# Layer-norm mean and variance sums: Pool pre-folds the four feature tiles in the QKV and expert stages, with matching schedule changes

A Trainium2 kernel in raw Bass, reviewed for correctness before it was run.

## The reference

~~~python
import numpy as np
import jax
import jax.numpy as jnp
def _softmax(x, axis=-1):
    return jax.nn.softmax(x, axis=axis)
def _gelu(x):
    return jax.nn.gelu(x, approximate=True)
def _silu(x):
    return jax.nn.silu(x)
def _sigmoid(x):
    return jax.nn.sigmoid(x)
def _layernorm(x, axis=-1, eps=1e-05):
    m = jnp.mean(x, axis=axis, keepdims=True)
    v = jnp.var(x, axis=axis, keepdims=True)
    return (x - m) / jnp.sqrt(v + eps)
def _scatter_add(tgt, idx, src, axis=0):
    return tgt.at[idx].add(src)
def _segment_sum(src, seg, n):
    return jax.ops.segment_sum(src, seg, n)
kernel_name = 'mk_prb_d2_jaxref_r4_2d12f4'
def setup_inputs(seed: int=0):
    np.random.seed(seed)
    _w = jnp.asarray
    def _L0_attn_setup():
        import jax, jax.numpy as jnp
        import numpy as np
        HIDDEN = 512
        NUM_HEADS = 16
        HEAD_SIZE = HIDDEN // NUM_HEADS
        SEQ = 512
        BATCH = 2
        def alibi_causal_bias(seq_len: int, num_heads: int) -> jnp.ndarray:
            i = jnp.arange(seq_len)[:, None]
            j = jnp.arange(seq_len)[None, :]
            dist = -(i - j).astype(jnp.float32)
            causal = jnp.where(j > i, -jnp.inf, 0.0)
            base = jnp.where(j > i, 0.0, dist) + causal
            if num_heads <= 8:
                slopes = jnp.asarray([1.0 / 2 ** k for k in range(num_heads)], jnp.float32)
            else:
                slopes = jnp.asarray([1.0 / 2 ** (k / 2) for k in range(num_heads)], jnp.float32)
            return slopes[None, :, None, None] * dist[None, None] * (j <= i)[None, None] + causal[None, None]
        key = jax.random.key(seed)
        ks = jax.random.split(key, 3)
        sd = 1.0 / np.sqrt(HIDDEN)
        return {'x': jax.random.normal(ks[0], (BATCH, SEQ, HIDDEN), jnp.float32), 'Wqkv': jax.random.normal(ks[1], (HIDDEN, 3 * HIDDEN), jnp.float32) * sd, 'bqkv': jnp.zeros((3 * HIDDEN,), jnp.float32), 'Wo': jax.random.normal(ks[2], (HIDDEN, HIDDEN), jnp.float32) * sd, 'bo': jnp.zeros((HIDDEN,), jnp.float32)}
    _L0_attn_in = _L0_attn_setup()
    def _L0_ffn_setup():
        import jax, jax.numpy as jnp
        import numpy as np
        H = 512
        key = jax.random.key(seed)
        ks = jax.random.split(key, 10)
        s = 1.0 / np.sqrt(H)
        x = jax.random.normal(ks[0], (4, 512, H), dtype=jnp.float32)
        Wg = jax.random.uniform(ks[1], (2, H), jnp.float32, -s, s)
        W0a = jax.random.uniform(ks[2], (2 * H, H), jnp.float32, -s, s)
        b0a = jax.random.uniform(ks[3], (2 * H,), jnp.float32, -s, s)
        W0b = jax.random.uniform(ks[4], (H, 2 * H), jnp.float32, -s, s)
        b0b = jax.random.uniform(ks[5], (H,), jnp.float32, -s, s)
        W1a = jax.random.uniform(ks[6], (2 * H, H), jnp.float32, -s, s)
        b1a = jax.random.uniform(ks[7], (2 * H,), jnp.float32, -s, s)
        W1b = jax.random.uniform(ks[8], (H, 2 * H), jnp.float32, -s, s)
        b1b = jax.random.uniform(ks[9], (H,), jnp.float32, -s, s)
        return {'x': x, 'Wg': Wg, 'W0a': W0a, 'b0a': b0a, 'W0b': W0b, 'b0b': b0b, 'W1a': W1a, 'b1a': b1a, 'W1b': W1b, 'b1b': b1b}
    _L0_ffn_in = _L0_ffn_setup()
    def _L1_attn_setup():
        import jax, jax.numpy as jnp
        import numpy as np
        EPS = 1e-05
        CHUNK = 128
        def lightning_attn(q, k, v, ld, chunk=CHUNK):
            b, n, h, d = q.shape
            nc = n // chunk
            idx = jnp.arange(chunk)
            diff = idx[:, None] - idx[None, :]
            mask = diff >= 0
            D = jnp.exp(ld[:, None, None] * jnp.where(mask, diff, 0)) * mask
            q_decay = jnp.exp(ld[None, :] * (idx + 1)[:, None])
            k_decay = jnp.exp(ld[None, :] * (chunk - 1 - idx)[:, None])
            chunk_decay = jnp.exp(ld * chunk)
            qc = jnp.moveaxis(q.reshape(b, nc, chunk, h, d), 1, 0)
            kc = jnp.moveaxis(k.reshape(b, nc, chunk, h, d), 1, 0)
            vc = jnp.moveaxis(v.reshape(b, nc, chunk, h, d), 1, 0)
            def step(S, inp):
                qb, kb, vb = inp
                scores = jnp.einsum('bchd,bshd->bhcs', qb, kb) * D[None]
                o_intra = jnp.einsum('bhcs,bshd->bchd', scores, vb)
                o_inter = jnp.einsum('bchd,bhde->bche', qb, S) * q_decay[None, :, :, None]
                S_new = chunk_decay[None, :, None, None] * S + jnp.einsum('bshd,bshe->bhde', kb * k_decay[None, :, :, None], vb)
                return (S_new, o_intra + o_inter)
            S0 = jnp.zeros((b, h, d, d), dtype=q.dtype)
            S_final, oc = jax.lax.scan(step, S0, (qc, kc, vc))
            out = jnp.moveaxis(oc, 0, 1).reshape(b, n, h, d)
            return (out, S_final)
        def group_rmsnorm_fused_gate(o, gate, w, num_heads):
            b, n, d = o.shape
            hd = d // num_heads
            o = o * jax.nn.sigmoid(gate)
            og = o.reshape(b, n, num_heads, hd)
            og = og * jax.lax.rsqrt(jnp.mean(og * og, axis=-1, keepdims=True) + EPS)
            return og.reshape(b, n, d) * w
        key = jax.random.key(seed)
        ks = jax.random.split(key, 10)
        B, N, D, H = (2, 1024, 512, 16)
        HD = D // H
        s = 1.0 / np.sqrt(D)
        x = jax.random.normal(ks[0], (B, N, D), dtype=jnp.float32)
        log_decay = -jax.random.uniform(ks[1], (H,), dtype=jnp.float32, minval=0.01, maxval=1.0)
        Wq = jax.random.normal(ks[2], (D, D), dtype=jnp.float32) * s
        Wk = jax.random.normal(ks[3], (D, D), dtype=jnp.float32) * s
        Wv = jax.random.normal(ks[4], (D, D), dtype=jnp.float32) * s
        Wo = jax.random.normal(ks[5], (D, D), dtype=jnp.float32) * s
        Wg1 = jax.random.normal(ks[6], (D, HD), dtype=jnp.float32) * s
        Wg2 = jax.random.normal(ks[7], (HD, D), dtype=jnp.float32) / np.sqrt(HD)
        norm_w = jnp.ones((D,), dtype=jnp.float32)
        return {'x': x, 'log_decay': log_decay, 'Wq': Wq, 'Wk': Wk, 'Wv': Wv, 'Wo': Wo, 'Wg1': Wg1, 'Wg2': Wg2, 'norm_w': norm_w}
    _L1_attn_in = _L1_attn_setup()
    def _L1_ffn_setup():
        import jax, jax.numpy as jnp
        import numpy as np
        EPS = 1e-08
        def _quantize(w):
            gamma = jnp.mean(jnp.abs(w))
            return jnp.clip(jnp.round(w / (gamma + EPS)), -1.0, 1.0)
        def _bitlinear(x, w):
            return jnp.matmul(x, _quantize(w).T)
        key = jax.random.key(seed)
        k1, k2, k3, k4 = jax.random.split(key, 4)
        d, h = (512, 1408)
        x = jax.random.normal(k1, (4, 512, d), dtype=jnp.float32)
        w1 = jax.random.normal(k2, (h, d), dtype=jnp.float32)
        w2 = jax.random.normal(k3, (h, d), dtype=jnp.float32)
        w3 = jax.random.normal(k4, (d, h), dtype=jnp.float32)
        return {'x': x, 'w1': w1, 'w2': w2, 'w3': w3}
    _L1_ffn_in = _L1_ffn_setup()
    _d = {'L0_attn_x': _L0_attn_in['x'], 'L0_attn_Wqkv': _L0_attn_in['Wqkv'], 'L0_attn_bqkv': _L0_attn_in['bqkv'], 'L0_attn_Wo': _L0_attn_in['Wo'], 'L0_attn_bo': _L0_attn_in['bo'], 'L0_ffn_Wg': _L0_ffn_in['Wg'], 'L0_ffn_W0a': _L0_ffn_in['W0a'], 'L0_ffn_b0a': _L0_ffn_in['b0a'], 'L0_ffn_W0b': _L0_ffn_in['W0b'], 'L0_ffn_b0b': _L0_ffn_in['b0b'], 'L0_ffn_W1a': _L0_ffn_in['W1a'], 'L0_ffn_b1a': _L0_ffn_in['b1a'], 'L0_ffn_W1b': _L0_ffn_in['W1b'], 'L0_ffn_b1b': _L0_ffn_in['b1b'], 'L1_attn_log_decay': _L1_attn_in['log_decay'], 'L1_attn_Wq': _L1_attn_in['Wq'], 'L1_attn_Wk': _L1_attn_in['Wk'], 'L1_attn_Wv': _L1_attn_in['Wv'], 'L1_attn_Wo': _L1_attn_in['Wo'], 'L1_attn_Wg1': _L1_attn_in['Wg1'], 'L1_attn_Wg2': _L1_attn_in['Wg2'], 'L1_attn_norm_w': _L1_attn_in['norm_w'], 'L1_ffn_w1': _L1_ffn_in['w1'], 'L1_ffn_w2': _L1_ffn_in['w2'], 'L1_ffn_w3': _L1_ffn_in['w3']}
    _x0 = _d['L0_attn_x']
    _d['L0_attn_x'] = jax.random.normal(jax.random.fold_in(jax.random.key(seed), 1), (1, 2048, 512), dtype=_x0.dtype)
    del _x0
    return _d
def reference(L0_attn_x, L0_attn_Wqkv, L0_attn_bqkv, L0_attn_Wo, L0_attn_bo, L0_ffn_Wg, L0_ffn_W0a, L0_ffn_b0a, L0_ffn_W0b, L0_ffn_b0b, L0_ffn_W1a, L0_ffn_b1a, L0_ffn_W1b, L0_ffn_b1b, L1_attn_log_decay, L1_attn_Wq, L1_attn_Wk, L1_attn_Wv, L1_attn_Wo, L1_attn_Wg1, L1_attn_Wg2, L1_attn_norm_w, L1_ffn_w1, L1_ffn_w2, L1_ffn_w3):
    def _L0_attn_ref(x, Wqkv, bqkv, Wo, bo):
        import jax, jax.numpy as jnp
        import numpy as np
        HIDDEN = 512
        NUM_HEADS = 16
        HEAD_SIZE = HIDDEN // NUM_HEADS
        SEQ = 512
        BATCH = 2
        def alibi_causal_bias(seq_len: int, num_heads: int) -> jnp.ndarray:
            i = jnp.arange(seq_len)[:, None]
            j = jnp.arange(seq_len)[None, :]
            dist = -(i - j).astype(jnp.float32)
            causal = jnp.where(j > i, -jnp.inf, 0.0)
            base = jnp.where(j > i, 0.0, dist) + causal
            if num_heads <= 8:
                slopes = jnp.asarray([1.0 / 2 ** k for k in range(num_heads)], jnp.float32)
            else:
                slopes = jnp.asarray([1.0 / 2 ** (k / 2) for k in range(num_heads)], jnp.float32)
            return slopes[None, :, None, None] * dist[None, None] * (j <= i)[None, None] + causal[None, None]
        b, s, h = x.shape
        scale = 1.0 / np.sqrt(HEAD_SIZE)
        qkv = x @ Wqkv + bqkv
        q, k, v = jnp.split(qkv, 3, axis=-1)
        def heads(t):
            return t.reshape(b, s, NUM_HEADS, HEAD_SIZE).transpose(0, 2, 1, 3)
        q, k, v = (heads(q), heads(k), heads(v))
        scores = jnp.einsum('bhid,bhjd->bhij', q, k) * scale
        scores = scores + alibi_causal_bias(s, NUM_HEADS)
        attn = jax.nn.softmax(scores, axis=-1)
        out = jnp.einsum('bhij,bhjd->bhid', attn, v)
        out = out.transpose(0, 2, 1, 3).reshape(b, s, NUM_HEADS * HEAD_SIZE)
        return out @ Wo + bo
    def _L0_ffn_ref(x, Wg, W0a, b0a, W0b, b0b, W1a, b1a, W1b, b1b):
        import jax, jax.numpy as jnp
        import numpy as np
        H = 512
        scores = jax.nn.softmax(jnp.einsum('bsh,eh->bse', x, Wg), axis=-1)
        top_expert = jnp.argmax(scores, axis=-1)
        h0 = jax.nn.gelu(jnp.einsum('bsh,fh->bsf', x, W0a) + b0a, approximate=False)
        out0 = jnp.einsum('bsf,hf->bsh', h0, W0b) + b0b
        h1 = jax.nn.relu(jnp.einsum('bsh,fh->bsf', x, W1a) + b1a)
        out1 = jnp.einsum('bsf,hf->bsh', h1, W1b) + b1b
        mask0 = (top_expert == 0).astype(x.dtype)[..., None]
        return out0 * mask0 + out1 * (1.0 - mask0)
    def _L1_attn_ref(x, log_decay, Wq, Wk, Wv, Wo, Wg1, Wg2, norm_w):
        import jax, jax.numpy as jnp
        import numpy as np
        EPS = 1e-05
        CHUNK = 128
        def lightning_attn(q, k, v, ld, chunk=CHUNK):
            b, n, h, d = q.shape
            nc = n // chunk
            idx = jnp.arange(chunk)
            diff = idx[:, None] - idx[None, :]
            mask = diff >= 0
            D = jnp.exp(ld[:, None, None] * jnp.where(mask, diff, 0)) * mask
            q_decay = jnp.exp(ld[None, :] * (idx + 1)[:, None])
            k_decay = jnp.exp(ld[None, :] * (chunk - 1 - idx)[:, None])
            chunk_decay = jnp.exp(ld * chunk)
            qc = jnp.moveaxis(q.reshape(b, nc, chunk, h, d), 1, 0)
            kc = jnp.moveaxis(k.reshape(b, nc, chunk, h, d), 1, 0)
            vc = jnp.moveaxis(v.reshape(b, nc, chunk, h, d), 1, 0)
            def step(S, inp):
                qb, kb, vb = inp
                scores = jnp.einsum('bchd,bshd->bhcs', qb, kb) * D[None]
                o_intra = jnp.einsum('bhcs,bshd->bchd', scores, vb)
                o_inter = jnp.einsum('bchd,bhde->bche', qb, S) * q_decay[None, :, :, None]
                S_new = chunk_decay[None, :, None, None] * S + jnp.einsum('bshd,bshe->bhde', kb * k_decay[None, :, :, None], vb)
                return (S_new, o_intra + o_inter)
            S0 = jnp.zeros((b, h, d, d), dtype=q.dtype)
            S_final, oc = jax.lax.scan(step, S0, (qc, kc, vc))
            out = jnp.moveaxis(oc, 0, 1).reshape(b, n, h, d)
            return (out, S_final)
        def group_rmsnorm_fused_gate(o, gate, w, num_heads):
            b, n, d = o.shape
            hd = d // num_heads
            o = o * jax.nn.sigmoid(gate)
            og = o.reshape(b, n, num_heads, hd)
            og = og * jax.lax.rsqrt(jnp.mean(og * og, axis=-1, keepdims=True) + EPS)
            return og.reshape(b, n, d) * w
        b, n, d = x.shape
        H = log_decay.shape[0]
        hd = d // H
        q = jax.nn.silu(jnp.einsum('bnd,de->bne', x, Wq).reshape(b, n, H, hd))
        k = jax.nn.silu(jnp.einsum('bnd,de->bne', x, Wk).reshape(b, n, H, hd))
        v = jax.nn.silu(jnp.einsum('bnd,de->bne', x, Wv).reshape(b, n, H, hd))
        o, _ = lightning_attn(q, k, v, log_decay)
        o = o.reshape(b, n, d)
        gate = jnp.einsum('bnk,kd->bnd', jnp.einsum('bnd,dk->bnk', x, Wg1), Wg2)
        o = group_rmsnorm_fused_gate(o, gate, norm_w, H)
        return jnp.einsum('bnd,de->bne', o, Wo)
    def _L1_ffn_ref(x, w1, w2, w3):
        import jax, jax.numpy as jnp
        import numpy as np
        EPS = 1e-08
        def _quantize(w):
            gamma = jnp.mean(jnp.abs(w))
            return jnp.clip(jnp.round(w / (gamma + EPS)), -1.0, 1.0)
        def _bitlinear(x, w):
            return jnp.matmul(x, _quantize(w).T)
        x1 = _bitlinear(x, w1)
        x2 = _bitlinear(x, w2)
        hidden = jax.nn.sigmoid(x1) * x2
        return _bitlinear(hidden, w3)
    x = L0_attn_x
    xn = _layernorm(x, axis=-1)
    x = x + _L0_attn_ref(xn, L0_attn_Wqkv, L0_attn_bqkv, L0_attn_Wo, L0_attn_bo) + _L0_ffn_ref(xn, L0_ffn_Wg, L0_ffn_W0a, L0_ffn_b0a, L0_ffn_W0b, L0_ffn_b0b, L0_ffn_W1a, L0_ffn_b1a, L0_ffn_W1b, L0_ffn_b1b)
    xn = _layernorm(x, axis=-1)
    x = x + _L1_attn_ref(xn, L1_attn_log_decay, L1_attn_Wq, L1_attn_Wk, L1_attn_Wv, L1_attn_Wo, L1_attn_Wg1, L1_attn_Wg2, L1_attn_norm_w) + _L1_ffn_ref(xn, L1_ffn_w1, L1_ffn_w2, L1_ffn_w3)
    return x
_drawn_inputs = setup_inputs
def setup_inputs(seed=0):
    import zlib
    import numpy as np
    out = dict(_drawn_inputs(seed))
    spreads = {'L0_attn_bqkv': (0.0, 0.1), 'L0_attn_bo': (0.0, 0.1), 'L1_attn_norm_w': (1.0, 0.6)}
    factors = {'L0_ffn_b0a': 3.993,
     'L0_ffn_b1a': 3.256,
     'L1_attn_log_decay': 54.142,
     'L1_attn_Wq': 64.0,
     'L1_attn_Wk': 64.0,
     'L1_attn_Wv': 21.368,
     'L1_attn_Wo': 8.0,
     'L1_attn_Wg1': 22.824,
     'L1_attn_Wg2': 23.052}
    for name, (base, spread) in spreads.items():
        noise = np.random.default_rng([zlib.crc32(name.encode()), seed]).standard_normal(out[name].shape)
        drawn = base * np.exp(spread * noise) if base else spread * noise
        out[name] = jnp.asarray(drawn.astype(out[name].dtype))
    for name, factor in factors.items():
        out[name] = (out[name] * factor).astype(out[name].dtype)
    return out
~~~

## The kernel before

This version passed the check below.

Parts that the change does not touch are left out, as marked.

~~~python
from contextlib import ExitStack
import numpy as np
import concourse.bass as bass
from concourse import mybir
F32 = mybir.dt.float32
F32R = mybir.dt.float32r
BF16 = mybir.dt.bfloat16
ALU = mybir.AluOpType
ACT = mybir.ActivationFunctionType
AX = mybir.AxisListType
P = 128
T = 2048
D = 512
KT = D // P
CH = 512
NCH = T // CH
NH = 16
HD = D // NH
HPG = P // HD
TT = CH // P
QT = T // P
FH = 1024
FT = FH // P
GH = 1408
GT = GH // P
LN_EPS = 1e-5
NEG = -1e30
class Stage:
# ... lines 29 to 36 left out
    def sb(self, name, shape, dt=F32):
        return self.stack.enter_context(self.nc.sbuf_tensor(f"{self.name}_{name}", shape, dt))
    def ps(self, name, shape):
        return self.stack.enter_context(self.nc.psum_tensor(f"{self.name}_{name}", shape, F32))
    def sem(self, name):
        self.sems.append(self.nc.alloc_semaphore(f"{self.name}_{name}"))
# ... lines 43 to 53 left out
    pool.wait_ge(sem, value)
    pool.sem_inc(passed, 1)
def chunk_loop(eng):
    with eng.Fori(0, NCH // 2) as r:
        for par in range(2):
            yield r, par, r * 2 + par
def feat(ap):
    return ap.rearrange("(k p) t -> p k t", p=P)
def tok(ap, c):
    return ap[:, :, bass.ds(c * CH, CH)]
class WeightSplit:
    def __init__(self, st, width, pieces, depth=4, stage=None):
        if stage is None:
            stage = [st.sb(f"wstage{i}", [P, width])[:] for i in range(depth)]
        self.pieces, self.stage, self.depth = pieces, stage, len(stage)
        depth = self.depth
        self.loaded = [st.sem(f"w_loaded{i}") for i in range(depth)]
        self.hi_done = st.sem("w_hi_done")
        self.lo_done = st.sem("w_lo_done")
    def load(self, eng, j):
        src, hi, lo = self.pieces[j]
        if j >= self.depth:
            eng.wait_ge(self.lo_done, j - self.depth + 1)
        eng.dma_start(self.stage[j % self.depth][:, 0:src.shape[-1]], src).then_inc(self.loaded[j % self.depth], 16)
    def load_all(self, eng):
        for j in range(len(self.pieces)):
            self.load(eng, j)
    def hi(self, act, j):
        src, hi, lo = self.pieces[j]
        act.wait_ge(self.loaded[j % self.depth], 16 * (j // self.depth + 1))
        act.activation(hi, self.stage[j % self.depth][:, 0:src.shape[-1]], ACT.Copy).then_inc(self.hi_done, 1)
    def hi_all(self, act):
        for j in range(len(self.pieces)):
            self.hi(act, j)
    def lo(self, eng, j):
        src, hi, lo = self.pieces[j]
        eng.wait_ge(self.hi_done, j + 1)
        eng.tensor_tensor(lo, self.stage[j % self.depth][:, 0:src.shape[-1]], hi.bitcast(F32),
                          ALU.subtract).then_inc(self.lo_done, 1)
    def lo_all(self, eng):
# ... lines 94 to 97 left out
class Quantizer:
    WIDTH = GH // 2
    PIECES = D * GH // P // WIDTH
# ... lines 101 to 109 left out
    def run(self, pool):
# ... lines 111 to 116 left out
        def magnitude(out, x):
            step(pool.tensor_scalar(self.above[:], x, 0.0, 2.0, ALU.max, ALU.mult))
            step(pool.tensor_tensor(out, self.above[:], x, ALU.subtract))
        def add(acc, x):
            step(pool.tensor_tensor(acc, acc, x, ALU.add))
        def fold(buf, n):
            while n > 1:
                add(buf[:, 0:n // 2], buf[:, n - n // 2:n])
                n -= n // 2
        def pieces_of(d):
            return d.rearrange("r n -> (r n)").rearrange("(k p n) -> k p n", p=P, n=self.WIDTH)
        def load(src, k):
            pool.dma_start(self.raw[k % 2][:], pieces_of(src)[k]).then_inc(self.loaded[k % 2], 16)
            pieces[k % 2] += 1
        for j, (w_d, q_d, sums_d) in enumerate(self.weights):
            load(w_d, 0)
            load(w_d, 1)
            for k in range(self.PIECES):
                pool.wait_ge(self.loaded[k % 2], pieces[k % 2] * 16)
                if k == 0:
                    magnitude(self.below[:], self.raw[0][:])
# ... lines 138 to 158 left out
            for k in range(self.PIECES):
                n = j * self.PIECES + k
                pool.wait_ge(self.loaded[k % 2], pieces[k % 2] * 16)
                if n:
                    pool.wait_ge(self.made, n)
# ... lines 164 to 173 left out
                if k + 2 < self.PIECES:
                    load(w_d, k + 2)
        pool.wait_ge(self.stored, len(self.weights) * self.PIECES * 16)
def three_passes(pe, out, wh, wl, xh, xl, first, last):
    pe.matmul(out, wh, xh, start=first, stop=False)
    pe.matmul(out, wh, xl, start=False, stop=False)
    return pe.matmul(out, wl, xh, start=False, stop=last)
def rsqrt_newton(dve, chain, out, tmp, root, var, eps):
    chain.link(dve.reciprocal(out, root))
    newton_step(dve, chain, out, tmp, var, eps)
def newton_step(dve, chain, out, tmp, var, eps):
    chain.link(dve.tensor_tensor(tmp, out, out, ALU.mult))
    chain.link(dve.scalar_tensor_tensor(out=tmp, in0=var, scalar=eps, in1=tmp, op0=ALU.add, op1=ALU.mult))
    chain.link(dve.tensor_scalar(tmp, tmp, -0.5, 1.5, ALU.mult, ALU.add))
    chain.link(dve.tensor_tensor(out, out, tmp, ALU.mult))
def normed_qkv_stage(nc, w_d, bqk_d, bv_d, x_d, xh_d, xl_d, qh_d, ql_d, kh_d, kl_d, v_d, alibi):
    NQK, NP = 2 * KT, 2 * KT + TT
    MEAN_AT, CENTER_AT, SQUARE_AT, VAR_AT, ROOT_AT, NORM_AT, LOW_AT = 0, 1, 1, 3, 3, 5, 8
    with Stage(nc, "qkv") as st:
        wh, wl = st.sb("wh", [P, KT, 3 * D], F32R), st.sb("wl", [P, KT, 3 * D], F32R)
        ws = WeightSplit(st, 3 * D, [(w_d[k * P:(k + 1) * P, :], wh[:, k, :], wl[:, k, :]) for k in range(KT)])
        bqk, bv = st.sb("bqk", [P, NQK]), st.sb("bv", [P, D])
        ones, eps = st.sb("ones", [P, P]), st.sb("eps", [P, 1])
        x = [st.sb(f"x{i}", [P, KT, CH]) for i in range(2)]
        xc, sq = st.sb("xc", [P, KT, CH]), st.sb("sq", [P, KT, CH])
        root, inv, tmp = st.sb("root", [P, CH]), st.sb("inv", [P, CH]), st.sb("tmp", [P, CH])
        xh = [st.sb(f"xh{i}", [P, KT, CH], F32R) for i in range(2)]
        xl = [st.sb(f"xl{i}", [P, KT, CH], F32R) for i in range(2)]
        full = st.sb("full", [P, 4, CH])
        hi, lo = st.sb("hi", [P, 4, CH], F32R), st.sb("lo", [P, 4, CH], F32R)
        vb = st.sb("vb", [P, TT, D])
        rounded = st.sb("rounded", [P, T], F32R)
        al_in, al_rounded, al_stored = st.sem("al_in"), st.sem("al_rounded"), st.sem("al_stored")
        acc = st.ps("acc", [P, 4, CH])
        mean, var = st.ps("mean", [P, 2, CH]), st.ps("var", [P, 2, CH])
        b_in, ones_set = st.sem("b_in"), st.sem("ones_set")
        x_in = [st.sem(f"x_in{i}") for i in range(2)]
        mean_ready, centered, squared = st.sem("mean_ready"), st.sem("centered"), st.sem("squared")
        var_ready, root_ready, newton = st.sem("var_ready"), st.sem("root_ready"), st.sem("newton")
        normed, xh_ready, xl_ready = st.sem("normed"), st.sem("xh_ready"), st.sem("xl_ready")
        made, taken = st.sem("made"), st.sem("taken")
# ... lines 215 to 219 left out
        LINKS = 5
        @block.sync
        def _(sp):
            def load_x(c):
                if c >= 2:
                    sp.wait_ge(centered, c - 1)
                sp.dma_start(x[c % 2][:], tok(feat(x_d), c)).then_inc(x_in[c % 2], 16)
            load_x(0)
            sp.dma_start(bqk[:], bqk_d).then_inc(b_in, 16)
# ... lines 229 to 231 left out
            for c in range(NCH):
                sp.wait_ge(xl_ready, c + 1)
                for dst, src in ((xh_d, xh), (xl_d, xl)):
                    sp.dma_start(tok(feat(dst), c), src[c % 2][:].bitcast(F32)).then_inc(xn_stored[c % 2], 16)
                if c + 2 < NCH:
                    load_x(c + 2)
                for m in range(NQK):
                    sp.wait_ge(lo_ready, c * NQK + m + 1)
                    f = slice(m % KT * P, (m % KT + 1) * P)
                    for dst, src in ((qh_d, hi), (ql_d, lo)) if m < KT else ((kh_d, hi), (kl_d, lo)):
                        sp.dma_start(dst[f, c * CH:(c + 1) * CH], src[:, m % 4, :].bitcast(F32)
                                     ).then_inc(qk_stored[m % 4], 16)
                sp.wait_ge(taken, (c + 1) * NP)
                sp.dma_start(v_d[c * CH:(c + 1) * CH, :].rearrange("(t p) d -> p t d", p=P), vb[:]).then_inc(v_stored, 16)
            for sem, n in [(xn_stored[i], NCH // 2 * 2) for i in range(2)] + [
                    (qk_stored[i], NCH * 2 * NQK // 4) for i in range(4)] + [(v_stored, NCH)]:
                sp.wait_ge(sem, n * 16)
        @block.tensor
        def _(pe):
            def mean_of(c):
                pe.wait_ge(x_in[c % 2], (c // 2 + 1) * 16)
                for k in range(KT):
                    last = pe.matmul(mean[:, c % 2, :], ones[:], x[c % 2][:, k, :], start=k == 0, stop=k == KT - 1)
                last.then_inc(mean_ready, 1)
            def var_of(c):
                pe.wait_ge(squared, c + 1)
                for k in range(KT):
                    last = pe.matmul(var[:, c % 2, :], ones[:], sq[:, k, :], start=k == 0, stop=k == KT - 1)
                last.then_inc(var_ready, 1)
            pe.wait_ge(ones_set, 2)
            mean_of(0)
            var_of(0)
            ws.wait(pe)
            for c in range(NCH):
                pe.wait_ge(xl_ready, c + 1)
                for m in range(NP):
                    n = c * NP + m
                    if n >= 4:
                        pe.wait_ge(taken, n - 3)
                    for k in range(KT):
                        edge = (k == 0, k == KT - 1)
                        if m < NQK:
                            s = slice(m * P, (m + 1) * P)
                            last = three_passes(pe, acc[:, m % 4, :], wh[:, k, s], wl[:, k, s],
# ... lines 276 to 280 left out
                    last.then_inc(made, 1)
                    if c + 1 < NCH and m == MEAN_AT:
                        mean_of(c + 1)
                    if c + 1 < NCH and m == VAR_AT:
                        var_of(c + 1)
        @block.scalar
        def _(act):
            def square(c):
                act.wait_ge(centered, c + 1)
                if c:
                    act.wait_ge(var_ready, c)
                act.activation(sq[:], xc[:], ACT.Square).then_inc(squared, 1)
            def take_root(c):
                act.wait_ge(var_ready, c + 1)
                if c:
                    act.wait_ge(normed, c)
                act.activation(root[:], var[:, c % 2, :], ACT.Sqrt, bias=eps[:, 0:1]).then_inc(root_ready, 1)
            def xn_high(c):
                act.wait_ge(normed, c + 1)
# ... lines 300 to 326 left out
        def _(dve):
            def center(c):
                dve.wait_ge(mean_ready, c + 1)
                if c:
                    dve.wait_ge(xl_ready, c)
# ... lines 332 to 344 left out
            def low(n):
                dve.wait_ge(hi_ready, n + 1)
                dve.tensor_tensor(lo[:, n % 4, :], full[:, n % 4, :], hi[:, n % 4, :].bitcast(F32),
                                  ALU.subtract).then_inc(lo_ready, 1)
            dve.memset(ones[:], 1.0 / D).then_inc(ones_set, 1)
            dve.memset(eps[:], LN_EPS).then_inc(ones_set, 1)
            center(0)
# ... lines 352 to 356 left out
            for c in range(NCH):
                for m in range(NP):
                    dve.wait_ge(made, c * NP + m + 1)
                    if m < NQK:
# ... lines 361 to 363 left out
                        dve.tensor_scalar(full[:, m % 4, :], acc[:, m % 4, :], bqk[:, m:m + 1],
                                          float(HD) ** -0.5 if m < KT else 1.0,
                                          ALU.add, ALU.mult).then_inc(taken, 1)
                        if m:
                            low(n - 1)
                    else:
                        t = m - NQK
                        if t == 0:
                            low(c * NQK + NQK - 1)
                            if c:
                                dve.wait_ge(v_stored, c * 16)
                        dve.tensor_tensor(vb[:, t, :], acc[:, m % 4, :], bv[:], ALU.add).then_inc(taken, 1)
                    if c + 1 < NCH:
                        if m == CENTER_AT:
                            center(c + 1)
                        if m == NORM_AT:
                            normalize(c + 1)
                        if m == LOW_AT:
                            xn_low(c + 1)
        @block.gpsimd
        def _(pool):
            ws.lo(pool, 0)
            ws.lo(pool, 1)
            for j, (src, dst) in enumerate(alibi):
                rows = rounded[0:src.shape[0], :]
                pool.dma_start(rows.bitcast(F32), src).then_inc(al_in, 16)
                pool.wait_ge(al_in, 16 * j + 16)
                pool.tensor_copy(rows, rows.bitcast(F32)).then_inc(al_rounded, 1)
                pool.wait_ge(al_rounded, j + 1)
                pool.dma_start(dst, rows.bitcast(F32)).then_inc(al_stored, 16)
                pool.wait_ge(al_stored, 16 * j + 16)
QROWS, SROWS, KROWS = 3 * HD, 3 * HD + 4, 3 * HD + 6
MAIN = [(c, kt) for c in range(NCH) for kt in range(TT * (c + 1))]
UNITS = [(t, g) for t in range(QT) for g in range(t // TT + 1)]
NS = len(MAIN)
FIRST_UNIT_STEP, LAST_UNIT_STEP = 9, 34
UNITS_AT = [[u for u in range(NS) if FIRST_UNIT_STEP + u * (LAST_UNIT_STEP - FIRST_UNIT_STEP) // NS == s]
            for s in range(NS)]
ROW_STEP = LAST_UNIT_STEP + 1
def main_span(c, kt):
    off = max(kt - TT * c, 0) * P
    return off, min(off, CH - 2 * P)
def unit_span(t, g):
    width = CH if g < t // TT else (t % TT + 1) * P
    return width, max(width, 2 * P)
def attention_stage(nc, cst_d, aq_d, ak_d, qh_d, ql_d, kh_d, kl_d, v_d, att_d, sum_d, ahead, ternary):
    with Stage(nc, "att") as st:
# ... lines 411 to 434 left out
        NPAIR = NH // 2
        LOADS = 2 * (2 * (3 + 1) + 3 + 1)
        MAX_LINKS = NCH + 2
# ... lines 438 to 446 left out
        def _(sp):
# ... lines 448 to 476 left out
            def max_rows(p, par, r):
                sp.wait_ge(rows_ready, p + 1)
                for h in range(2):
                    for part in range(2):
                        src = rows[(part * 2 + h) * QT:(part * 2 + h + 1) * QT, :]
                        dst = qs[par][h][SROWS + part:SROWS + part + 1, :].rearrange("a (t q) -> a t q", q=P)
                        sp.dma_start(dst.bitcast(F32), src.bitcast(F32)).then_inc(row_in[par], 16)
            load(0, 0)
            max_rows(0, 0, 0)
# ... lines 486 to 590 left out
        def _(dve):
# ... lines 592 to 597 left out
            def finish_max(p):
# ... lines 599 to 607 left out
                dve.wait_ge(rows_made, p + 2)
                dve.tensor_copy(rows[:], unit[0:2 * 2 * QT, 0, 0:P]).then_inc(rows_ready, 1)
            def body(p, par, r, more):
                for s, (c, kt) in enumerate(MAIN):
# ... lines 612 to 658 left out
def expert_stage(nc, name, expert, act_fn, w, split, wg_d, bias_d, xh_d, xl_d, resid_d, out_d,
                 att_d=None, sum_d=None, inv_d=None, zh_d=None, zl_d=None):
    proj, norm = att_d is not None, zh_d is not None
    wah, wal, wbh, wbl = w.wah, w.wal, w.wbh, w.wbl
    MEAN_AT, CENTER_AT, SQUARE_AT, VAR_AT, ROOT_AT, INVERT_AT = 1, 2, 3, 3, 5, 5
    BIAS_AT, RESID_AT, SPLIT_AT = 3, 4, 6
    with Stage(nc, name) as st:
        if proj:
            woh, wol = w.woh, w.wol
            at = [st.sb(f"at{i}", [P, KT, CH]) for i in range(2)]
            ath, atl = st.sb("ath", [P, KT, CH], F32R), st.sb("atl", [P, KT, CH], F32R)
            inv = st.sb("inv", [P, KT, CH])
            sums = st.sb("sums", [P, NH * T // P])
            sum_in, inverted, inv_out = st.sem("sum_in"), st.sem("inverted"), st.sem("inv_out")
            inv_in, at_normed = st.sem("inv_in"), st.sem("at_normed")
            by_rows = [d.rearrange("h (a b) -> (h a) b", b=NH * T // P) for d in (sum_d, inv_d)]
        if split:
            ws = WeightSplit(st, FH, w.pieces)
        if norm:
            ones, eps = st.sb("ones", [P, P]), st.sb("eps", [P, 1])
            yc, sq = st.sb("yc", [P, KT, CH]), st.sb("sq", [P, KT, CH])
            zh, zl = st.sb("zh", [P, KT, CH], F32R), st.sb("zl", [P, KT, CH], F32R)
            root, rinv, tmp = st.sb("root", [P, CH]), st.sb("rinv", [P, CH]), st.sb("tmp", [P, CH])
            stat = st.ps("stat", [P, CH])
            ones_set, mean_ready, centered = st.sem("ones_set"), st.sem("mean_ready"), st.sem("centered")
            squared, var_ready, root_ready = st.sem("squared"), st.sem("var_ready"), st.sem("root_ready")
            newton, normed = st.sem("newton"), st.sem("normed")
            zh_ready, zl_ready, z_stored = st.sem("zh_ready"), st.sem("zl_ready"), st.sem("z_stored")
            LINKS = 5
        wg = st.sb("wg", [P, 2, KT])
        wd = st.sb("wd", [P, KT])
        wdw = st.sb("wdw", [P, KT, P])
        wdh, wdl = st.sb("wdh", [P, KT, P], F32R), st.sb("wdl", [P, KT, P], F32R)
        bias = st.sb("bias", [P, FT + 2 * KT])
        xh = [st.sb(f"xh{i}", [P, KT, CH], F32R) for i in range(2)]
        xl = [st.sb(f"xl{i}", [P, KT, CH], F32R) for i in range(2)]
        resid = st.sb("resid", [P, KT, CH])
        mask = st.sb("mask", [P, CH])
        hid = st.sb("hid", [P, 2, CH])
# ... lines 698 to 701 left out
        s_in, gate_w = st.sem("s_in"), st.sem("gate_w")
        x_in = [st.sem(f"x_in{i}") for i in range(2)]
        at_in, r_in = [st.sem(f"at_in{i}") for i in range(2)], st.sem("r_in")
        gated, masks = st.sem("gated"), st.sem("masks")
# ... lines 706 to 712 left out
        LEAD = 2 * FT
        def scale(eng, c):
            eng.wait_ge(newton, (c + 1) * LINKS)
            eng.wait_ge(squared, c + 1)
            eng.tensor_tensor(yc[:], yc[:], rinv[:].rearrange("p (a t) -> p a t", a=1).to_broadcast([P, KT, CH]),
                              ALU.mult).then_inc(normed, 1)
# ... lines 719 to 724 left out
        def _(sp):
# ... lines 726 to 732 left out
            for r, par, c in chunks(sp):
                sp.wait_ge(downed, c * FT + FT)
                sp.dma_start(xh[par][:].bitcast(F32), tok(feat(xh_d), c)).then_inc(x_in[par], 16)
                sp.dma_start(xl[par][:].bitcast(F32), tok(feat(xl_d), c)).then_inc(x_in[par], 16)
                if split and c == 0:
                    for j in range(KT, len(w.pieces)):
                        ws.load(sp, j)
                if proj:
                    sp.wait_ge(at_lo, c + 1)
                    sp.dma_start(at[par][:], tok(feat(att_d), c)).then_inc(at_in[par], 16)
                    sp.wait_ge(inv_out, 16)
                    sp.wait_ge(at_normed, c + 1)
                    for h in range(NH):
                        s = slice(h % HPG * HD, (h % HPG + 1) * HD)
                        sp.dma_start(inv[s, h // HPG, :], inv_d[h:h + 1, bass.ds(c * CH, CH)].to_broadcast([HD, CH])
                                     ).then_inc(inv_in, 16)
                sp.wait_ge(resided, c + 1)
                sp.dma_start(resid[:], tok(feat(resid_d), c)).then_inc(r_in, 16)
        @block.tensor
        def _(pe):
            def mean_of(c):
                pe.wait_ge(added, c + 2)
                for k in range(KT):
                    last = pe.matmul(stat[:], ones[:], y[:, k, :], start=k == 0, stop=k == KT - 1)
                last.then_inc(mean_ready, 1)
            def var_of(c):
                pe.wait_ge(squared, c + 1)
                for k in range(KT):
                    last = pe.matmul(stat[:], ones[:], sq[:, k, :], start=k == 0, stop=k == KT - 1)
                last.then_inc(var_ready, 1)
            pe.sem_inc(downed, LEAD)
            if proj:
                pe.sem_inc(at_used, 1)
            if norm:
                pe.wait_ge(ones_set, 2)
            pe.wait_ge(gate_w, 4)
            if split:
                ws.wait(pe, KT)
            for r, par, c in chunks(pe):
                def up_product(f):
                    pe.wait_ge(activated, c * FT + f + 1)
                    for k in range(KT):
                        s = slice(f * P, (f + 1) * P)
                        last = three_passes(pe, up[:, f % 2, :], wah[:, k, s], wal[:, k, s],
                                            xh[par][:, k, :], xl[par][:, k, :], k == 0, k == KT - 1)
                    last.then_inc(upped, 1)
                def down_product(f):
# ... lines 780 to 786 left out
                    last.then_inc(downed, 1)
                pe.wait_ge(x_in[par], r * 32 + 32)
                pe.wait_ge(masks, c + 1)
                for k in range(KT):
# ... lines 791 to 794 left out
                up_product(1)
                pe.wait_ge(added, c + 1)
                for f in range(FT):
                    down_product(f)
# ... lines 799 to 816 left out
        def _(act):
            def square(c):
                act.wait_ge(centered, c + 1)
                act.activation(sq[:], yc[:], ACT.Square).then_inc(squared, 1)
            def take_root(c):
                act.wait_ge(var_ready, c + 1)
                act.activation(root[:], stat[:], ACT.Sqrt, bias=eps[:, 0:1]).then_inc(root_ready, 1)
            def z_high(c):
                act.wait_ge(normed, c + 1)
# ... lines 826 to 838 left out
            for r, par, c in chunks(act):
# ... lines 840 to 861 left out
                if proj:
                    act.wait_ge(added, c + 2)
                    act.dma_start(tok(feat(out_d), c), y[:]).then_inc(stored, 16)
            if norm:
# ... lines 866 to 869 left out
        def _(dve):
            def center(c):
                dve.wait_ge(mean_ready, c + 1)
                if c:
                    dve.wait_ge(zl_ready, c)
# ... lines 875 to 891 left out
            if norm:
                dve.memset(ones[:], 1.0 / D).then_inc(ones_set, 1)
                dve.memset(eps[:], LN_EPS).then_inc(ones_set, 1)
            if proj:
# ... lines 896 to 906 left out
            for r, par, c in chunks(dve):
# ... lines 908 to 916 left out
                for f in range(FT):
# ... lines 918 to 926 left out
                    if f == BIAS_AT:
# ... lines 928 to 933 left out
                        for m in range(KT):
                            dve.tensor_scalar(y[:, m, :], mask[:], bias[:, FT + m:FT + m + 1],
                                              bias[:, FT + KT + m:FT + KT + m + 1], ALU.mult, ALU.add).then_inc(biased, 1)
                    if f == RESID_AT:
                        dve.wait_ge(r_in, c * 16 + 16)
                        dve.wait_ge(biased, c * KT + 2 * KT)
                        dve.tensor_tensor(y[:], y[:], resid[:], ALU.add).then_inc(resided, 1)
                    if norm and c and f == INVERT_AT:
                        chain = invert(c - 1)
                    if norm and c and f == INVERT_AT + 1:
                        refine(chain)
                dve.wait_ge(resided, c + 2)
                dve.wait_ge(downed, c * FT + FT + LEAD)
                if proj:
                    dve.wait_ge(at_used, c + 2)
                dve.tensor_tensor(y[:], y[:], down[:], ALU.add).then_inc(added, 1)
            if norm:
                center(NCH - 1)
                refine(invert(NCH - 1))
                scale(dve, NCH - 1)
                dve.wait_ge(z_stored, (NCH - 1) * 32)
                z_low(dve, NCH - 1)
        @block.gpsimd
        def _(pool):
            def z_rest(c):
                scale(pool, c)
                z_low(pool, c)
                z_store(c)
            def z_store(c):
                pool.wait_ge(zl_ready, c + 1)
                pool.dma_start(tok(feat(zh_d), c), zh[:].bitcast(F32)).then_inc(z_stored, 16)
                pool.dma_start(tok(feat(zl_d), c), zl[:].bitcast(F32)).then_inc(z_stored, 16)
            pool.sem_inc(biased, KT)
            if proj:
                pool.sem_inc(at_normed, 1)
                for r, par, c in chunks(pool):
                    wait_alone(pool, at_in[par], r * 16 + 16, passed)
                    wait_alone(pool, inv_in, (c + 1) * NH * 16, passed)
                    pool.tensor_tensor(at[par][:], at[par][:], inv[:], ALU.mult).then_inc(at_normed, 1)
                pool.wait_ge(stored, NCH * 16 + 16)
                return
            pool.sem_inc(y_free, 1)
            if split:
                ws.lo_all(pool)
            for r, par, c in chunks(pool):
                if norm and c:
                    z_rest(c - 1)
                wait_alone(pool, added, c + 2, passed)
                pool.dma_start(tok(feat(out_d), c), y[:]).then_inc(stored, 16)
                pool.wait_ge(stored, c * 16 + 16)
                if norm and c:
                    pool.wait_ge(z_stored, c * 32)
                pool.sem_inc(y_free, 1)
            if norm:
                z_store(NCH - 1)
                pool.wait_ge(z_stored, NCH * 32)
def glu_stage(nc, w1_d, w2_d, w3_d, xh_d, xl_d, resid_d, out_d):
    LOAD = 3
    with Stage(nc, "glu") as st:
        w1, w2 = st.sb("w1", [P, KT, GH], F32R), st.sb("w2", [P, KT, GH], F32R)
        w3 = st.sb("w3", [P, GT, D], F32R)
        xh = [st.sb(f"xh{i}", [P, KT, CH], F32R) for i in range(2)]
        xl = [st.sb(f"xl{i}", [P, KT, CH], F32R) for i in range(2)]
        resid, y = st.sb("resid", [P, KT, CH]), st.sb("y", [P, KT, CH])
        sig, hid = st.sb("sig", [P, 2, CH]), st.sb("hid", [P, 2, CH])
        hh, hl = st.sb("hh", [P, 2, CH], F32R), st.sb("hl", [P, 2, CH], F32R)
        u1, u2, down = st.ps("u1", [P, 2, CH]), st.ps("u2", [P, 2, CH]), st.ps("down", [P, KT, CH])
        edges = [0, 2] + list(range(2 + LOAD, GT, LOAD)) + [GT]
        loads = [range(a, b) for a, b in zip(edges[:-1], edges[1:])]
        load_of = {f: i for i, fs in enumerate(loads) for f in fs}
        up_in, down_in = [st.sem(f"up_in{i}") for i in range(len(loads))], [st.sem(f"down_in{i}") for i in range(len(loads))]
        x_in, r_in = [st.sem(f"x_in{i}") for i in range(2)], st.sem("r_in")
        upped, sig_ready, hid_ready = st.sem("upped"), st.sem("sig_ready"), st.sem("hid_ready")
        hi_ready, lo_ready, downed = st.sem("hi_ready"), st.sem("lo_ready"), st.sem("downed")
        added, y_ready, stored, y_free = st.sem("added"), st.sem("y_ready"), st.sem("stored"), st.sem("y_free")
        passed = st.sem("passed")
        block = st.block()
        LEAD = 2 * GT
# ... lines 1012 to 1018 left out
        def _(sp):
            load_weights(sp, 0)
            for r, par, c in chunk_loop(sp):
                sp.wait_ge(downed, c * GT + GT)
                sp.dma_start(xh[par][:].bitcast(F32), tok(feat(xh_d), c)).then_inc(x_in[par], 16)
                sp.dma_start(xl[par][:].bitcast(F32), tok(feat(xl_d), c)).then_inc(x_in[par], 16)
                sp.wait_ge(y_ready, c + 1)
                sp.dma_start(resid[:], tok(feat(resid_d), c)).then_inc(r_in, 16)
        @block.tensor
        def _(pe):
            pe.sem_inc(downed, LEAD)
            for r, par, c in chunk_loop(pe):
# ... lines 1031 to 1040 left out
                def down_product(f):
# ... lines 1042 to 1048 left out
                    last.then_inc(downed, 1)
                pe.wait_ge(x_in[par], r * 32 + 32)
                up_product(0)
                up_product(1)
                pe.wait_ge(added, c + 1)
                for f in range(GT):
                    down_product(f)
# ... lines 1056 to 1058 left out
        def _(act):
            act.wait_ge(x_in[0], 32)
            for i in range(1, len(loads)):
                load_weights(act, i)
# ... lines 1063 to 1075 left out
        def _(dve):
# ... lines 1077 to 1080 left out
            for r, par, c in chunk_loop(dve):
# ... lines 1082 to 1094 left out
                dve.wait_ge(downed, c * GT + GT + LEAD)
                dve.tensor_tensor(y[:], resid[:], down[:], ALU.add).then_inc(added, 1)
                dve.wait_ge(added, c + 2)
                dve.sem_inc(y_ready, 1)
        @block.gpsimd
        def _(pool):
            pool.sem_inc(y_free, 1)
            for r, par, c in chunk_loop(pool):
                wait_alone(pool, added, c + 2, passed)
                pool.dma_start(tok(feat(out_d), c), y[:]).then_inc(stored, 16)
                pool.wait_ge(stored, c * 16 + 16)
                pool.sem_inc(y_free, 1)
NI = TT * KT
BANKS = 3
class Ring:
    READER = {"q": "act", "k": "act", "v": "act", "gk": "act", "gate": "act",
# ... lines 1111 to 1128 left out
def lightning_stage(nc, cst_d, w_d, wg1_d, wg2_d, decay_p_d, decay_f_d, norm_w_d, xh_d, xl_d, resid_d, out_d):
    with Stage(nc, "lin") as st:
        NC = 4 * P + HD + KT * P + P + 1
# ... lines 1132 to 1176 left out
        LINKS = 5
# ... lines 1178 to 1187 left out
        def _(sp):
            for dst, src in ((cst, cst_d), (ld_p, decay_p_d), (ld_f, decay_f_d), (nw, norm_w_d)):
                sp.dma_start(dst[:], src).then_inc(s_in, 16)
            for j in range(KT):
                ws.load(sp, j)
            sp.wait_ge(zeroed, 1)
            sp.dma_start(g2[0:HD, :], wg2_d).then_inc(g2_in, 16)
            for c in range(NCH):
                if c:
                    sp.wait_ge(made, rg.made("gk", c - 1))
                sp.dma_start(xh[:].bitcast(F32), tok(feat(xh_d), c)).then_inc(x_in, 16)
                sp.dma_start(xl[:].bitcast(F32), tok(feat(xl_d), c)).then_inc(x_in, 16)
                if c == 0:
                    for j in range(KT, len(ws.pieces)):
# ... lines 1202 to 1212 left out
        def _(pe):
# ... lines 1214 to 1227 left out
            def mean_squares(c):
                pe.wait_ge(squared, c + 1)
                pe.wait_ge(fresh_ready, (c + 1) * NI)
                for g in range(KT):
# ... lines 1232 to 1234 left out
            def spread_inverses(c):
                pe.wait_ge(newton, (c + 1) * LINKS)
                for g in range(KT):
                    pe.matmul(slot("spread", c, g), spread[:, g * P:(g + 1) * P], inv[:], start=True,
                              stop=True).then_inc(made, 1)
            def output(c):
                ws.wait(pe)
# ... lines 1242 to 1248 left out
            def score(c, i):
                t, g = divmod(i, KT)
                pe.wait_ge(qblk_ready, c * NI + i + 1)
                pe.matmul(slot("score", c, i), kt_[:, g, t * P:(t + 1) * P],
                          qblk[:, t % 2, g].rearrange("p h c -> p (h c)"), start=True, stop=True).then_inc(made, 1)
            def attend(c, i):
                t, g = divmod(i, KT)
# ... lines 1256 to 1275 left out
                pe.matmul(upd[:, 0:P], kd[:, g, t, :], v[:, t, g * P:(g + 1) * P], start=True,
                          stop=True).then_inc(updated, 1)
            pe.wait_ge(s_in, 4 * 16)
            pe.wait_ge(g2_in, 16)
            pe.wait_ge(zeroed, 5)
            for c in range(NCH):
                pe.wait_ge(x_in, c * 32 + 32)
                ws.wait(pe, KT)
                for m in range(KT):
# ... lines 1285 to 1302 left out
                for g in range(KT):
                    out = slot("gate", c, g)
                    if g == 0:
                        wait_taken(pe, "gk", c)
                    pe.matmul(out, g2[:, g * P:(g + 1) * P], gk[:], start=True, stop=True).then_inc(made, 1)
                for g in range(KT):
                    out = slot("turn", c, g)
# ... lines 1310 to 1323 left out
        def _(act):
            def take(dst, fn, kind, c, n=0):
                act.activation(dst, arrived(act, kind, c, n), fn).then_inc(taken["act"], 1)
            def square(c):
                act.wait_ge(gated, c + 1)
                act.activation(sq[:], og[:], ACT.Square).then_inc(squared, 1)
            def take_root(c):
                act.wait_ge(ms_made, c + 1)
# ... lines 1332 to 1384 left out
        def _(dve):
# ... lines 1386 to 1418 left out
            def advance(c, i):
# ... lines 1420 to 1426 left out
                dve.scalar_tensor_tensor(out=state[:, g, :], in0=state[:, g, :], scalar=c_decay[:, g:g + 1],
                                         in1=fresh[:], op0=ALU.mult, op1=ALU.add).then_inc(state_ready, 1)
            dve.memset(g2[:], 0.0).then_inc(zeroed, 1)
            dve.memset(g1h[:].bitcast(F32), 0.0).then_inc(zeroed, 1)
# ... lines 1431 to 1501 left out
def build(nc, i, out):
    def dram(name, shape):
        return nc.dram_tensor(name, shape, F32).ap()
# ... lines 1505 to 1527 left out
def kernel(**inputs):
# ... lines 1529 to 1553 left out
    for name, v in arrays.items():
        given[f"in_{name}"] = _np.ascontiguousarray(v)
        aps[name] = nc.dram_tensor(f"in_{name}", v.shape, _mybir.dt.from_np(v.dtype), kind="ExternalInput").ap()
    out = nc.dram_tensor("out", (D, T), F32, kind="ExternalOutput").ap()
# ... lines 1558 to 1561 left out
~~~

## The change

The mean and variance of each layer norm were formed by four fp32 matmuls against a matrix of ones, one per feature tile. Pool now adds the four tiles into one with two `tensor_tensor` adds (`fold_tiles`), so TensorE needs a single ones-matmul per statistic. The QKV schedule constants move later to leave Pool time for the folds, and the ALiBi rounding is spread between the chunks on Pool. The expert stage that produces the second norm gets the same treatment.

~~~diff
--- before.py
+++ after.py
@@ -65,10 +65,9 @@
     def __init__(self, st, width, pieces, depth=4, stage=None):
         if stage is None:
             stage = [st.sb(f"wstage{i}", [P, width])[:] for i in range(depth)]
         self.pieces, self.stage, self.depth = pieces, stage, len(stage)
-        depth = self.depth
-        self.loaded = [st.sem(f"w_loaded{i}") for i in range(depth)]
+        self.loaded = [st.sem(f"w_loaded{i}") for i in range(self.depth)]
         self.hi_done = st.sem("w_hi_done")
         self.lo_done = st.sem("w_lo_done")
     def load(self, eng, j):
         src, hi, lo = self.pieces[j]
@@ -185,18 +184,23 @@
     chain.link(dve.tensor_tensor(tmp, out, out, ALU.mult))
     chain.link(dve.scalar_tensor_tensor(out=tmp, in0=var, scalar=eps, in1=tmp, op0=ALU.add, op1=ALU.mult))
     chain.link(dve.tensor_scalar(tmp, tmp, -0.5, 1.5, ALU.mult, ALU.add))
     chain.link(dve.tensor_tensor(out, out, tmp, ALU.mult))
+def fold_tiles(pool, fold, tiles, folded, n):
+    pool.tensor_tensor(fold[:], tiles[:, 0:2, :], tiles[:, 2:4, :], ALU.add).then_inc(folded, 1)
+    pool.wait_ge(folded, 2 * n + 1)
+    pool.tensor_tensor(fold[:, 0, :], fold[:, 0, :], fold[:, 1, :], ALU.add).then_inc(folded, 1)
 def normed_qkv_stage(nc, w_d, bqk_d, bv_d, x_d, xh_d, xl_d, qh_d, ql_d, kh_d, kl_d, v_d, alibi):
     NQK, NP = 2 * KT, 2 * KT + TT
-    MEAN_AT, CENTER_AT, SQUARE_AT, VAR_AT, ROOT_AT, NORM_AT, LOW_AT = 0, 1, 1, 3, 3, 5, 8
+    MEAN_AT, CENTER_AT, SQUARE_AT, VAR_AT, ROOT_AT, NORM_AT, LOW_AT = 0, 1, 1, 5, 5, 6, 9
     with Stage(nc, "qkv") as st:
         wh, wl = st.sb("wh", [P, KT, 3 * D], F32R), st.sb("wl", [P, KT, 3 * D], F32R)
         ws = WeightSplit(st, 3 * D, [(w_d[k * P:(k + 1) * P, :], wh[:, k, :], wl[:, k, :]) for k in range(KT)])
         bqk, bv = st.sb("bqk", [P, NQK]), st.sb("bv", [P, D])
         ones, eps = st.sb("ones", [P, P]), st.sb("eps", [P, 1])
         x = [st.sb(f"x{i}", [P, KT, CH]) for i in range(2)]
         xc, sq = st.sb("xc", [P, KT, CH]), st.sb("sq", [P, KT, CH])
+        fold, folded = st.sb("fold", [P, 2, CH]), st.sem("folded")
         root, inv, tmp = st.sb("root", [P, CH]), st.sb("inv", [P, CH]), st.sb("tmp", [P, CH])
         xh = [st.sb(f"xh{i}", [P, KT, CH], F32R) for i in range(2)]
         xl = [st.sb(f"xl{i}", [P, KT, CH], F32R) for i in range(2)]
         full = st.sb("full", [P, 4, CH])
@@ -248,17 +252,13 @@
                 sp.wait_ge(sem, n * 16)
         @block.tensor
         def _(pe):
             def mean_of(c):
-                pe.wait_ge(x_in[c % 2], (c // 2 + 1) * 16)
-                for k in range(KT):
-                    last = pe.matmul(mean[:, c % 2, :], ones[:], x[c % 2][:, k, :], start=k == 0, stop=k == KT - 1)
-                last.then_inc(mean_ready, 1)
+                pe.wait_ge(folded, 4 * c + 2)
+                pe.matmul(mean[:, c % 2, :], ones[:], fold[:, 0, :], start=True, stop=True).then_inc(mean_ready, 1)
             def var_of(c):
-                pe.wait_ge(squared, c + 1)
-                for k in range(KT):
-                    last = pe.matmul(var[:, c % 2, :], ones[:], sq[:, k, :], start=k == 0, stop=k == KT - 1)
-                last.then_inc(var_ready, 1)
+                pe.wait_ge(folded, 4 * c + 4)
+                pe.matmul(var[:, c % 2, :], ones[:], fold[:, 0, :], start=True, stop=True).then_inc(var_ready, 1)
             pe.wait_ge(ones_set, 2)
             mean_of(0)
             var_of(0)
             ws.wait(pe)
@@ -381,18 +381,32 @@
                         if m == LOW_AT:
                             xn_low(c + 1)
         @block.gpsimd
         def _(pool):
+            def fold_x(c):
+                pool.wait_ge(x_in[c % 2], (c // 2 + 1) * 16)
+                if c:
+                    pool.wait_ge(var_ready, c)
+                fold_tiles(pool, fold, x[c % 2], folded, 2 * c)
+            def fold_squares(c):
+                pool.wait_ge(squared, c + 1)
+                pool.wait_ge(mean_ready, c + 1)
+                fold_tiles(pool, fold, sq, folded, 2 * c + 1)
+            fold_x(0)
+            fold_squares(0)
             ws.lo(pool, 0)
             ws.lo(pool, 1)
-            for j, (src, dst) in enumerate(alibi):
-                rows = rounded[0:src.shape[0], :]
-                pool.dma_start(rows.bitcast(F32), src).then_inc(al_in, 16)
-                pool.wait_ge(al_in, 16 * j + 16)
-                pool.tensor_copy(rows, rows.bitcast(F32)).then_inc(al_rounded, 1)
-                pool.wait_ge(al_rounded, j + 1)
-                pool.dma_start(dst, rows.bitcast(F32)).then_inc(al_stored, 16)
-                pool.wait_ge(al_stored, 16 * j + 16)
+            for c in range(1, NCH):
+                fold_x(c)
+                fold_squares(c)
+                for j, (src, dst) in list(enumerate(alibi))[c - 1:c]:
+                    rows = rounded[0:src.shape[0], :]
+                    pool.dma_start(rows.bitcast(F32), src).then_inc(al_in, 16)
+                    pool.wait_ge(al_in, 16 * j + 16)
+                    pool.tensor_copy(rows, rows.bitcast(F32)).then_inc(al_rounded, 1)
+                    pool.wait_ge(al_rounded, j + 1)
+                    pool.dma_start(dst, rows.bitcast(F32)).then_inc(al_stored, 16)
+                    pool.wait_ge(al_stored, 16 * j + 16)
 QROWS, SROWS, KROWS = 3 * HD, 3 * HD + 4, 3 * HD + 6
 MAIN = [(c, kt) for c in range(NCH) for kt in range(TT * (c + 1))]
 UNITS = [(t, g) for t in range(QT) for g in range(t // TT + 1)]
 NS = len(MAIN)
@@ -678,8 +692,9 @@
             ones, eps = st.sb("ones", [P, P]), st.sb("eps", [P, 1])
             yc, sq = st.sb("yc", [P, KT, CH]), st.sb("sq", [P, KT, CH])
             zh, zl = st.sb("zh", [P, KT, CH], F32R), st.sb("zl", [P, KT, CH], F32R)
             root, rinv, tmp = st.sb("root", [P, CH]), st.sb("rinv", [P, CH]), st.sb("tmp", [P, CH])
+            fold, folded = st.sb("fold", [P, 2, CH]), st.sem("folded")
             stat = st.ps("stat", [P, CH])
             ones_set, mean_ready, centered = st.sem("ones_set"), st.sem("mean_ready"), st.sem("centered")
             squared, var_ready, root_ready = st.sem("squared"), st.sem("var_ready"), st.sem("root_ready")
             newton, normed = st.sem("newton"), st.sem("normed")
@@ -750,17 +765,13 @@
                 sp.dma_start(resid[:], tok(feat(resid_d), c)).then_inc(r_in, 16)
         @block.tensor
         def _(pe):
             def mean_of(c):
-                pe.wait_ge(added, c + 2)
-                for k in range(KT):
-                    last = pe.matmul(stat[:], ones[:], y[:, k, :], start=k == 0, stop=k == KT - 1)
-                last.then_inc(mean_ready, 1)
+                pe.wait_ge(folded, 4 * c + 2)
+                pe.matmul(stat[:], ones[:], fold[:, 0, :], start=True, stop=True).then_inc(mean_ready, 1)
             def var_of(c):
-                pe.wait_ge(squared, c + 1)
-                for k in range(KT):
-                    last = pe.matmul(stat[:], ones[:], sq[:, k, :], start=k == 0, stop=k == KT - 1)
-                last.then_inc(var_ready, 1)
+                pe.wait_ge(folded, 4 * c + 4)
+                pe.matmul(stat[:], ones[:], fold[:, 0, :], start=True, stop=True).then_inc(var_ready, 1)
             pe.sem_inc(downed, LEAD)
             if proj:
                 pe.sem_inc(at_used, 1)
             if norm:
@@ -954,8 +965,16 @@
                 dve.wait_ge(z_stored, (NCH - 1) * 32)
                 z_low(dve, NCH - 1)
         @block.gpsimd
         def _(pool):
+            def fold_y(c):
+                if c:
+                    pool.wait_ge(var_ready, c)
+                fold_tiles(pool, fold, y, folded, 2 * c)
+            def fold_squares(c):
+                pool.wait_ge(squared, c + 1)
+                pool.wait_ge(mean_ready, c + 1)
+                fold_tiles(pool, fold, sq, folded, 2 * c + 1)
             def z_rest(c):
                 scale(pool, c)
                 z_low(pool, c)
                 z_store(c)
@@ -976,16 +995,20 @@
             if split:
                 ws.lo_all(pool)
             for r, par, c in chunks(pool):
                 if norm and c:
+                    fold_squares(c - 1)
                     z_rest(c - 1)
                 wait_alone(pool, added, c + 2, passed)
+                if norm:
+                    fold_y(c)
                 pool.dma_start(tok(feat(out_d), c), y[:]).then_inc(stored, 16)
                 pool.wait_ge(stored, c * 16 + 16)
                 if norm and c:
                     pool.wait_ge(z_stored, c * 32)
                 pool.sem_inc(y_free, 1)
             if norm:
+                fold_squares(NCH - 1)
                 z_store(NCH - 1)
                 pool.wait_ge(z_stored, NCH * 32)
 def glu_stage(nc, w1_d, w2_d, w3_d, xh_d, xl_d, resid_d, out_d):
     LOAD = 3
~~~

## The check

The check is the build for the chip, then a run in the instruction-level simulator with its race detector on. The run must end, and the outputs must be finite and agree with the reference within bounds. The ways it can end:

A. it passes
B. a data race: two accesses to the same memory (SBUF, PSUM or DRAM) that nothing orders, a PSUM bank conflict among them
C. a semaphore race: a wait that different increments can meet, or an increment or clear that is not ordered with a wait and can change what the wait sees
D. deadlock or hang: instructions wait on each other for ever, whether the build finds the cycle, the simulator stops, or the run times out
E. NaN or inf turns up in an output or on the way
F. wrong values: finite, but they differ from the reference by more than the check allows
G. a read of memory that was never written or still holds another tile's data, or an access out of bounds
H. the build refuses the kernel: no space, an operand or instruction that the hardware rules do not allow, or a check of the builder such as low-precision accumulation
I. the chip stops the program with an error

## The review, before the run

**`folded` counts.** Each `fold_tiles` call increments twice. With `n = 2 * c` the inner wait is `2 * n + 1 = 4c+1` and the fold ends at 4c+2. With `n = 2 * c + 1` the inner wait is 4c+3 and the fold ends at 4c+4. PE waits for `4 * c + 2` in `mean_of` and `4 * c + 4` in `var_of`, which match. Four chunks end at 16. Only Pool increments the semaphore. The inner wait also covers the read-after-write on `fold` between the two adds.

**Reuse of `fold`.** Pool writes it and PE reads `fold[:, 0, :]`. The squares fold waits `mean_ready, c + 1`. The next tile fold waits `var_ready, c`, which is the count after `var_of(c-1)`. Both overwrites follow the PE read.

**`x` in QKV.** `load_x(c)` waits `centered, c - 1`. That follows `center(c-2)`, then `mean_ready`, then `folded`, so Pool's read of the same buffer has finished. PE no longer sees `x_in` directly; PE and DVE inherit it through `folded` and `mean_ready`.

**`sq`.** In QKV, `square(c)` waits `var_ready, c`, which follows Pool's read of the previous squares. The expert `square` has no such wait. However, `center(c)` waits `zl_ready, c`, which lies behind newton, root and `var_ready`, so this is also closed.

**`y` in the expert stage.** `fold_y` follows `wait_alone(pool, added, c + 2, passed)`. Its only read of `y` completes at the inner `folded` wait, before `pool.sem_inc(y_free, 1)`. The store and `center` only read `y`.

**`stat` bank.** `mean_of(c)` dropped its direct `added, c + 2` wait. It still gets that order through Pool: `added`, then `fold_y`, then `folded`. DVE's newton read of the previous variance comes before `added` in DVE order. `var_of` follows `squared`, which follows `centered`, so the mean has been read before it is overwritten.

**Cycles, QKV.**
- At start: `x_in`, folded 2, mean, center, square, folded 4, var. Pool runs `ws.lo` only behind its two folds in its own order. The weight halves need only `hi_done`, and PE needs them only after `var_of(0)`.
- Steady state: PE issues `mean_of` after m=0, DVE centers at m=1, ACT squares at m=1, PE takes the variance after m=5, ACT takes the root at m=5, DVE normalizes at m=6. DVE's `low(5)` needs only ACT's fifth high part, which precedes the root.
- `LOW_AT` = 9 is inside `NP` = 12.

**Cycles, expert.** In chunk c, PE reaches `mean_of(c-1)` at f=1, which needs `fold_y(c-1)` from Pool's previous trip. That trip waits only on work from chunk c-1. At f=3 `var_of(c-1)` needs `fold_squares(c-1)`, which Pool places before `z_rest(c-1)`. The reverse order would have blocked on newton. The tail runs `fold_squares(NCH - 1)` before the last `z_store`. The `proj` branch returns early and never touches the folds.

**ALiBi slices.** `[c - 1:c]` for c = 1..3 covers j = 0, 1, 2. The attention stage takes `aq_d` and `ak_d`, so two entries are expected and both are handled. A fourth would be dropped.

**Space.** `fold` costs 4 KiB per partition. The visible QKV buffers come to about 188 KiB with it, and the norm expert stage to about 195 KiB if it splits weights. The Trainium skill's SBUF page gives about 208 KiB usable. No PSUM is added.

**Numerics and shapes.** Only the fp32 addition order changes. `[P, 2, CH]` slices match, all of `fold` is written before it is read, and Pool touches SBUF only. The `WeightSplit` edit is equivalent.

**Least trusted place.** The ACT loop in QKV is not shown. If `xn_high` were tied to a moved constant such that it fell outside `NQK` = 8, DVE would wait for ever at `xn_low`. The old `LOW_AT` of 8 suggests that it runs by the end of that loop, which would still be early enough.

Chances: A 88%, B 3%, C 1%, D 3%, E 0.5%, F 1.5%, G 1%, H 1.5%, I 0.5%.

Forecast: A

## The result

The version passed the check.

## Which parts matter

Each of these was run through the same check:

- the change without its part at lines 252 to 394 (from `pe.wait_ge(x_in[c % 2], (c // 2 + 1) * 16)`) of the kernel before: passed the check

## Why

The version passed, so no access, count or cycle that the check looks at is broken. The riskiest places hold as follows.

**`fold` in the QKV stage.** One buffer carries both sums. Pool writes all of it in the first add of `fold_tiles`, and PE reads `fold[:, 0, :]`.

- The tile fold of chunk c waits `pool.wait_ge(var_ready, c)`, so `var_of(c-1)` has read its sum. For chunks 2 and 3 nothing else orders the two: `x_in` can arrive early, and the ALiBi copies wait on their own semaphores. For chunk 1 `ws.lo` stands between and waits `hi_done`, whose place in ACT's stream is not shown. Without this line Pool could overwrite `fold` under the matmul (not run).
- The squares fold waits `mean_ready, c + 1`. That order also follows from `squared`, because `square` waits `centered` and `center` waits `mean_ready`. The explicit line states what the chain already gives.

**`fold` in the expert stage.** There `fold_y(c)` comes after `z_rest(c - 1)`. Its `scale` waits `newton`, which lies behind the previous variance, so `var_ready, c` is backed by that chain.

**Counts.** A call adds two to `folded`. Over one chunk the values are 4c+1 and 4c+2 for the mean, then 4c+3 and 4c+4 for the squares. They match `2 * n + 1` inside the helper and the two PE waits. Passing `c` for `n` would make the inner wait too low after the first call, and the second add could start before the first had finished (not run).

**Release of `x` and `y`.** Within `fold_tiles` the tile buffer is read only by the first add, and the inner wait on `folded` confirms that add.

- For `y` this comes before `pool.sem_inc(y_free, 1)` in Pool order.
- For `x`, `load_x` waits `centered`, which follows `mean_ready` and so follows `folded`.

**Order on Pool in the expert stage.** `fold_squares(c - 1)` stands before `z_rest(c - 1)`. If the two were swapped, Pool would stop first in `scale`, at `eng.wait_ge(newton, (c + 1) * LINKS)`. Newton needs the root, the root needs `var_ready`, and `var_of` needs the fold that stands later in Pool's own stream. That would be a hang (not run). The tail keeps the same order: `fold_squares(NCH - 1)` precedes `z_store(NCH - 1)`.

**`stat`.** The mean and the variance share this bank. `mean_of(c)` no longer waits `added` directly, but Pool does, in the `wait_alone` just before `fold_y(c)`, and `folded` passes the order on.

**Numbers.** Four accumulating matmuls became two fp32 adds and one matmul with `start=True, stop=True`. The sum is over the same 512 features in another order.

**The run with a part left out.** It restores the QKV statistic matmuls and the old Pool code, and keeps the new schedule constants, the unused `fold` in QKV and the whole expert part. It passed. So the expert part stands without the QKV folds, and the later `VAR_AT`, `ROOT_AT`, `NORM_AT` and `LOW_AT` are legal with the old matmuls as well. It does not single out any line as needed.

**Not settled.** No run drops one wait, so the claims about slips rest on reading the code. The length of `alibi` is not printed: `[c - 1:c]` covers three entries, and the pass suggests that no needed entry was dropped. No timing is shown, so any gain in speed is open.

## On a chip

The pass says nothing about speed: the Trainium skill's SBUF page says that a VectorE instruction with two SBUF inputs contends for the shared ports with a GpSimd instruction that reads SBUF, so the new Pool adds and DVE's own `tensor_tensor` work may block each other. That affects time and not values. No run on a chip is shown.

## The review in hindsight

The forecast was right. The deciding steps were the count table for `folded` (4c+1 to 4c+4 against the PE waits), the two-way ordering of `fold`, and the observation that `fold_squares(c-1)` stands before `z_rest(c-1)`, since "The reverse order would have blocked on newton."

One step is loose. The review wrote "DVE's `low(5)` needs only ACT's fifth high part, which precedes the root." The helper waits `dve.wait_ge(hi_ready, n + 1)`, so index 5 needs the sixth high part. That this part precedes the root depends on the ACT loop, which is left out, and was stated as fact. The review did name that loop as its least trusted place.

The review also did not separate the waits that carry the order alone, such as `var_ready, c` in the QKV `fold_x` for chunks 2 and 3, from those that a chain already implies, such as `mean_ready` in `fold_squares`. This does not change the forecast.

## What to carry to other kernels

When a step of a reduction moves to another engine, write out the new semaphore's value for every call and compare it with each wait. Then check the shared scratch buffer in both directions: the consumer after the write, and the next write after the consumer. Check where the new step stands in its engine's own program order, because a wait placed before it that depends on its result would hang. Where a direct wait was replaced, as with `added` for `stat`, follow the chain through the new semaphore until the old order is recovered.
